# A change to a kernel

A Trainium2 kernel in Tile. Each change is traced through the code before it is run; then its result is given, and at the end why.

## The inputs

The reference program's inputs, by name, type and shape:

~~~text
L0_attn_x: float32 [8, 1024, 256]
L0_attn_Mq: float32 [256, 512]
L0_attn_Mk: float32 [256, 512]
L0_attn_Mv: float32 [256, 256]
L0_ffn_w_gate: float32 [704, 256]
L0_ffn_w_up: float32 [704, 256]
L0_ffn_w_down: float32 [256, 704]
L1_attn_w_qkv: float32 [256, 768]
L1_attn_b_qkv: float32 [768]
L1_attn_g_q: float32 [16]
L1_attn_be_q: float32 [16]
L1_attn_g_k: float32 [16]
L1_attn_be_k: float32 [16]
L1_attn_w_proj: float32 [256, 256]
L1_attn_b_proj: float32 [256]
L1_ffn_W: float32 [256, 256]
L1_ffn_b: float32 [256]
L1_ffn_R: float32 [8, 256]
L1_ffn_A: float32 [8, 16, 256]
L1_ffn_B: float32 [8, 256, 16]
~~~

## The kernel

This version passes the check below. Parts that the changes do not touch are left out, as marked.

~~~python
from contextlib import ExitStack, contextmanager
import concourse.bass as bass
import concourse.tile as tile
from concourse import mybir
from concourse.masks import make_identity
from concourse._compat import with_exitstack
F32 = mybir.dt.float32
AF = mybir.ActivationFunctionType
ALU = mybir.AluOpType
# ... lines 10 to 18 stand in the diff
        self.over = False
        self.advance()
    def advance(self):
        try:
# ... lines 23 to 91 stand in the diff
    ctx: ExitStack,
    tc: tile.TileContext,
    x_in: bass.AP,
    mq: bass.AP,
    mk: bass.AP,
    mv: bass.AP,
# ... lines 98 to 114 left out
):
    nc = tc.nc
    B, C, D = x_in.shape
    NT = C // P
    KD = D // P
    H0, K0 = 8, 64
    V0 = D // H0
    NPR = H0 // 2
    FF = w_gate.shape[0]
    BLK = 16
    FCH = [(i * P, min(P, FF - i * P)) for i in range((FF + P - 1) // P)]
    NF = len(FCH)
    HALF = FF // 2
    H1, HD = 16, 16
    NG, HG = 4, 4
    W = HG * HD
    E = ffn_rT.shape[1]
    ER = ffn_aT.shape[1]
    RK = ER // E
    const = ctx.enter_context(tc.tile_pool(name="const", bufs=1))
    work = ctx.enter_context(tc.tile_pool(name="work", bufs=2))
    psum = ctx.enter_context(tc.tile_pool(name="psum", bufs=1, space=PSUM))
    acc_bank = psum.tile([P, 512], F32, name="acc")
    rings, turn = {}, {}
    @contextmanager
    def banks(pairs, singles):
        with tc.tile_pool(name="banks", bufs=1, space=PSUM, reuse_waits="tile") as pool:
            rings["u"] = [pool.tile([P, 2, 512], F32, name=f"pair{i}") for i in range(pairs)]
# ... lines 143 to 145 left out
    clock = Clock()
# ... lines 147 to 151 left out
        return take_bank("u")
    def psum_m():
        return take_bank("m")
    def flat(t):
        return t.rearrange("p a b -> p (a b)")
# ... lines 157 to 165 stand in the diff
        x = work.tile([P, NT, D], F32, tag="x", name=f"x_{b}", bufs=3)
        xv = x_in[b].rearrange("(n p) d -> p n d", p=P)
        for h in range(2):
            s = slice(h * NT // 2, (h + 1) * NT // 2)
            nc.sync.dma_start(out=x[:, s, :], in_=xv[:, s, :])
        return x
    xs = {0: load_x(0)}
    carry = []
    blocks = {}
    ready = {}
    ident = const.tile([P, P], F32, name="ident")
    make_identity(nc, ident)
    neg_half = const.tile([P, 64], F32, name="neg_half")
    nc.vector.memset(neg_half, -0.5)
    order = const.tile([P, E], F32, name="order")
    for e in range(E):
        nc.vector.memset(order[:, e : e + 1], float(E - e))
    def load_kxn(src, name):
        k, n = src.shape
        t = const.tile([P, k // P, n], F32, name=name)
        nc.sync.dma_start(out=t, in_=src.rearrange("(c p) n -> p c n", p=P))
        return t
    mv_sb = load_kxn(mv, "mv_sb")
    mq_sb = load_kxn(mq, "mq_sb")
    mk_sb = load_kxn(mk, "mk_sb")
    def rsqrt(dst, n, step=16):
        for c in range(0, n, step):
            w = min(step, n - c)
            yield 0, 0
            nc.gpsimd.tensor_tensor(
                dst[:, c : c + w], dst[:, c : c + w], neg_half[:, :w], ALU.pow
            )
# ... lines 198 to 247 stand in the diff
        blocks = T.rearrange("p (b k) -> p b k", k=BLK)
        def spread(r):
            return r[:rows, :nb].unsqueeze(2).to_broadcast([rows, nb, BLK])
        def small(tag):
            return work.tile([P, 64], F32, tag=f"q_{tag}", name=f"q_{tag}_{name}", bufs=3)
# ... lines 253 to 256 left out
        if exact:
            r_ = work.tile([P, 64], F32, tag="q_r", name=f"q_r_{name}", bufs=1)[:rows, :nb]
            nc.vector.tensor_scalar(m_, s_, 1.0 / 6.0, None, ALU.mult)
            nc.vector.scalar_tensor_tensor(r_, m_, -4.0, s_, ALU.mult, ALU.add)
            nc.vector.scalar_tensor_tensor(r_, m_, -2.0, r_, ALU.mult, ALU.add)
            nc.vector.scalar_tensor_tensor(s_, r_, 1.0 / 6.0, m_, ALU.mult, ALU.add)
            nc.vector.tensor_scalar(s_, s_, 1e-12, None, ALU.max)
        else:
            nc.vector.tensor_scalar(s_, s_, 1.0 / 6.0, 1e-12, ALU.mult, ALU.max)
        nc.vector.reciprocal(m_, s_)
        yield 0, n / 700
        c = w3([P, NF * P], f"q_c_{name}")
        K = c[:rows, :n]
# ... lines 270 to 283 stand in the diff
    def before_attention0(b, res):
        v = w8([P, NT, D], f"v0_{b}")
        res["v"] = v
        def rest():
            while "xnT" not in res:
                yield LAG
            xnT = res["xnT"]
            for t2 in range(0, NT, 2):
                while res["tiles"] < t2 + 2:
                    yield LAG
                yield 1.7, 0
                pv = psum_m()
                for i in range(2):
                    t = t2 + i
                    for c in range(KD):
                        nc.tensor.matmul(
                            pv[:, i * D : (i + 1) * D],
                            xnT[:, c, t * P : (t + 1) * P],
                            mv_sb[:, c, :],
                            start=(c == 0),
                            stop=(c == KD - 1),
                        )
                nc.scalar.copy(v[:, t2 : t2 + 2, :].rearrange("p t d -> p (t d)"), pv)
            while b == 1 and blocks[0] < NT - 1:
                yield LAG
# ... lines 309 to 316 stand in the diff
        pp = psum_m()
        ppv = pp.rearrange("p (r t) -> p r t", r=NPR)
        for pr in range(NPR):
            for c in range(KD):
                nc.tensor.matmul(
                    ppv[:, pr, :],
                    w[:, c, pr * P : (pr + 1) * P],
                    xnT[:, c, blk * P : (blk + 1) * P],
                    start=(c == 0),
                    stop=(c == KD - 1),
                )
        dst = w3([P, NPR, P], f"qk0_{b}_{blk}_{which}")
        res[blk, which] = dst
        if which == 0:
            nc.scalar.activation(dst, ppv, AF.Copy, scale=1.0 / float(K0) ** 0.5)
        else:
            nc.scalar.copy(dst, ppv)
# ... lines 334 to 339 left out
    def attention0(b, res, halves=False):
# ... lines 341 to 345 left out
        def scores(n):
# ... lines 347 to 349 left out
            for hi in range(2):
                r = slice(hi * K0, (hi + 1) * K0)
                k = res[blk, 1 if j % 2 == hi else 2]
# ... lines 353 to 359 left out
            nm = work.tile([P, 1], F32, tag="nm0", name=f"nm0_{b}_{n}", bufs=4)
            nc.vector.tensor_reduce(nm, s, AX.XY, ALU.max, negate=True)
            ex = w_ex(f"ex0_{b}_{n}")
            z = work.tile([P, 1], F32, tag="z0", name=f"z0_{b}_{n}", bufs=4)
            nc.scalar.activation(ex, s, AF.Exp, bias=nm, accum_out=z)
            exs[n], zs[n] = ex, z
        def weights(n):
            j = n % H0
# ... lines 368 to 374 stand in the diff
            p, t = divmod(blk, 2)
            if n % (2 * H0) == 0:
                acc[p] = acc_bank.rearrange("p (t h n) -> p t h n", t=2, h=2)
            po, ex, vz = acc[p], exs.pop(n), vzs.pop(n)
            for h in range(H0):
                nc.tensor.matmul(
                    po[(h % 4) * V0 : (h % 4 + 1) * V0, t, h // 4, :],
                    vz[:, h, :],
# ... lines 383 to 387 left out
        def finish(p):
            oT = work.tile([P, 512], F32, tag="oT", name=f"oT0_{b}_{p}", bufs=1)
            nc.scalar.copy(oT, acc[p].rearrange("p t h n -> p (t h n)"))
            def rest():
                pt = psum_m()
                for i in range(4):
                    nc.tensor.transpose(
                        pt[:, i * P : (i + 1) * P], oT[:, i * P : (i + 1) * P], ident
                    )
                two = x[:, 2 * p : 2 * p + 2, :].rearrange("p t d -> p (t d)")
                nc.vector.tensor_tensor(two, two, pt, ALU.add)
                ready[b] = 2 * p + 2
# ... lines 400 to 404 left out
        rest = None
        for n in range(0, N, 2):
            blk, j = divmod(n, H0)
            blocks[b] = blk
            spent = 0.0
# ... lines 410 to 412 left out
            scores(n + 1)
            weights(n)
            if j in (0, 2) and blk + 1 < NT:
                project0(b, res, blk + 1, j // 2)
                spent += 1.7
# ... lines 418 to 423 stand in the diff
            if rest is not None:
                rest()
                rest = None
                spent += 0.5
            if n >= 2:
                rest = before(n)
            yield spent
        def last():
            weights(N - 1)
            carry.insert(0, before(N))
        carry.append(last)
    wgT = const.tile([P, KD, FF], F32, name="wgT")
    wuT = const.tile([P, KD, FF], F32, name="wuT")
    wdT = const.tile([P, NF, D], F32, name="wdT")
    def prepare_fp4_weights():
        def rows_of(src, dst, nm):
            for i0, i1 in ((0, 2), (2, 4), (4, 5), (5, 6)):
# ... lines 441 to 448 left out
                yield from fp4(wq, n * D, rows, f"{nm}_{i0}", exact=True)
                yield 0.44, 0
                pt = psum_m().rearrange("p (c n) -> p c n", c=KD)
                for i in range(n):
                    for c in range(KD):
                        nc.tensor.transpose(
                            pt[:, c, i * P : i * P + rows],
                            wq[:rows, i * D + c * P : i * D + (c + 1) * P],
                            ident[:rows, :rows],
                        )
                nc.scalar.copy(dst[:, :, r0 : r0 + n * rows], pt[:, :, : n * rows])
        def down_rows(i):
            wq = w4([P, NF * P], f"wd_{i}")
            nc.sync.dma_start(out=wq[:, :FF], in_=w_down[i * P : (i + 1) * P, :])
            nc.gpsimd.memset(wq[:, FF:], 0.0)
            yield from fp4(wq, FF, P, f"wd_{i}", exact=True)
# ... lines 465 to 471 stand in the diff
        for f0, f1 in ((0, 4), (4, 6)):
            yield 0.11 * (f1 - f0), 0
            pt = psum_m()
            for f in range(f0, f1):
                nc.tensor.transpose(
                    pt[:, (f - f0) * P : (f - f0 + 1) * P], src[:, f * P : (f + 1) * P], ident
                )
            nc.scalar.copy(
                dst[:, f0:f1, :], pt[:, : (f1 - f0) * P].rearrange("p (f t) -> p f t", t=P)
            )
    def feedforward0(b, done):
        x = xs[b]
# ... lines 484 to 497 stand in the diff
            pt = psum_m()
            for i in range(2 * KD):
# ... lines 500 to 506 stand in the diff
        def product(xqT, i, wT, f):
            s = psum_m()
            for c in range(KD):
                nc.tensor.matmul(
                    s[:, :HALF],
                    xqT[:, i, c, :],
                    wT[:, c, f * HALF : (f + 1) * HALF],
                    start=(c == 0),
                    stop=(c == KD - 1),
                )
            return s[:, :HALF]
        def one(t):
# ... lines 519 to 535 stand in the diff
                part = h[:, f * HALF : (f + 1) * HALF]
                nc.vector.tensor_tensor(part, part, s, ALU.mult)
            yield from fp4(h, FF, P, f"h_{nm}")
            hT = big([P, NF, P], f"hT_{nm}")
            yield from transpose_ff(hT, h)
            yield LAG
            yield 2.6, 0.4
            po = psum_m()
            for f in range(NF):
                nc.tensor.matmul(
                    po[:, :D], hT[:, f, :], wdT[:, f, :], start=(f == 0), stop=(f == NF - 1)
# ... lines 547 to 557 stand in the diff
    bproj_sb = const.tile([P, D], F32, name="bproj_sb")
    bffn_sb = const.tile([P, D], F32, name="bffn_sb")
    bv_sb = const.tile([P, KD], F32, name="bv_sb")
    gb_sb = const.tile([P, 2, 2, HD], F32, name="gb_sb")
    wT_sb = const.tile([P, KD, D], F32, name="wT_sb")
    arT_sb = const.tile([P, KD, ER + E], F32, name="arT_sb")
    bT_sb = const.tile([ER, D], F32, name="bT_sb")
    def load_layer1_weights():
        nc.sync.dma_start(out=wqkv_sb, in_=w_qkv.rearrange("(c p) n -> p c n", p=P))
        nc.sync.dma_start(out=wproj_sb, in_=w_proj.rearrange("(c p) n -> p c n", p=P))
        nc.sync.dma_start(
            out=bqk_sb.rearrange("p s n -> p (s n)"), in_=b_qkv[: 2 * D].partition_broadcast(P)
        )
        nc.sync.dma_start(out=bproj_sb, in_=b_proj.partition_broadcast(P))
        nc.sync.dma_start(out=bffn_sb, in_=ffn_b.partition_broadcast(P))
        nc.sync.dma_start(out=bv_sb, in_=b_qkv[2 * D :].rearrange("(c p) -> p c", p=P))
        for i, (g, be) in enumerate(((g_q, be_q), (g_k, be_k))):
# ... lines 575 to 591 left out
    def prepare_layer1():
        load_layer1_weights()
        for c in range(KD):
            yield 0, 1.2
            center(wqkv_sb[:, c, : 2 * D], 2 * H1, f"w{c}")
# ... lines 597 to 599 left out
        pb = psum_m()
        for c in range(KD):
            rows = w4([P, P], f"bv_{c}")
            nc.vector.tensor_scalar(
                rows, ident, 0.0, bv_sb[:, c : c + 1], ALU.mult, ALU.add
            )
            nc.tensor.matmul(
                pb[:, :D], rows, wproj_sb[:, c, :], start=(c == 0), stop=(c == KD - 1)
            )
# ... lines 609 to 615 stand in the diff
        for t in (k_aug, *v_aug):
            nc.gpsimd.memset(t, 0.0)
            nc.gpsimd.memset(t[:, :, :, HD : HD + 1], 1.0)
    heads_done = {}
    group_done = {"values": 0}
    group = {}
    def heads_T(dst, src, t4):
        pt = psum_m()
        for i in range(4):
            nc.tensor.transpose(
                pt[:, i * P : (i + 1) * P],
                src[:, t4 + i].rearrange("p h d -> p (h d)"),
                ident,
            )
        nc.scalar.copy(dst[:, t4 * P : (t4 + 4) * P], pt)
    def prepare_group(b, g, res):
        G = b * NG + g
        nm = f"{b}_{g}"
        while "xnT" not in res or group_done["values"] < G - 2:
            yield LAG
        xnT = res["xnT"]
# ... lines 637 to 639 left out
        for t2 in range(0, NT, 2):
            while res["tiles"] < t2 + 2:
# ... lines 642 to 683 left out
        for s, dst in ((1, k_aug), (0, qa)):
            part = qk[:, :, s, :].rearrange("p t (h d) -> p t h d", h=HG)
            gain, bias = (
# ... lines 687 to 693 left out
        for dst, dT in ((k_aug, kT), (qa, qT)):
# ... lines 695 to 699 left out
        group[G] = (kT, qT)
    def maxima(G):
# ... lines 702 to 711 left out
        for s in range(32):
            t, half, hp = s // 4, s // 2 % 2, s % 2
            pms = []
            for i in range(2):
                h = 2 * hp + i
                r = slice(h * 32, (h + 1) * 32)
                pm = psum_m()
# ... lines 719 to 725 left out
                pms.append((h, pm))
            for h, pm in pms:
                nc.vector.tensor_reduce(
                    mx[:, half, t, h : h + 1], pm, AX.X, ALU.max, negate=True
                )
            if s % 16 == 15:
# ... lines 732 to 737 stand in the diff
                heads_T(group[G][1], q_aug[G % 2], s // 19 * 4)
    def attention1(b, o):
        exs = {}
        def scores(G, s):
            kT, qT = group[G]
            half, t, i = s // 16, s // 2 % 8, 1 - s % 2
            ex = w_ex(f"ex1_{G}_{s}")
            for k in range(2):
                h = 2 * i + k
                r = slice(h * 32, (h + 1) * 32)
                su = psum_m()
# ... lines 749 to 754 left out
                )
                nc.scalar.activation(ex[:, k, :], su, AF.Exp)
                exs[h] = ex[:, k, :]
        def values(G, half, t, exs):
# ... lines 759 to 765 stand in the diff
                    stop=(t == NT - 1),
                    skip_group_check=True,
                )
            if t < NT - 1:
                return None
            group_done["values"] += half
            oT = work.tile([P, 512], F32, tag="oT", name=f"oT1_{G}_{half}", bufs=1)
            nc.vector.tensor_copy(oT, acc_bank)
            return G, half, oT
        def give(G, half, oT):
            g = G % NG
            pt = psum_m()
            for i in range(4):
                nc.tensor.transpose(
                    pt[:, i * P : (i + 1) * P], oT[:, i * P : (i + 1) * P], ident
                )
            ptv = pt.rearrange("p (t h d) -> p t h d", t=4, h=HG)
# ... lines 783 to 794 left out
        for g in range(NG):
            G = b * NG + g
            more = G + 1 < B * NG
            nxt = maxima(G + 1) if more else iter(())
            for i in range(16):
                spent = 0.0
                next(nxt, None)
                scores(G, 2 * i)
                if carry:
                    carry.pop(0)()
                    spent += 0.7
                if out_of is not None:
                    give(*out_of)
                    out_of = None
                    spent += 0.5
                if i == 9 and more:
                    heads_T(group[G + 1][1], q_aug[(G + 1) % 2], 0)
                    spent += 0.5
                if i == 2 and put_off:
                    heads_T(group[G][1], q_aug[G % 2], 4)
                    spent += 0.5
# ... lines 816 to 821 stand in the diff
            next(nxt, None)
            put_off = True
        def last():
            out_of = values(*behind)
            def rest():
                give(*out_of)
# ... lines 828 to 836 stand in the diff
            yield 0.44, 0
            pt = psum_m()
            for i in range(2):
                for c in range(KD):
                    nc.tensor.transpose(
                        pt[:, (i * KD + c) * P : (i * KD + c + 1) * P],
                        o[:, t2 + i, c * P : (c + 1) * P],
                        ident,
                    )
            oT = w3([P, 2, KD, P], f"oTTs_{b}_{t2}")
            nc.scalar.copy(oT.rearrange("p t c n -> p (t c n)"), pt)
            yield LAG
            yield 1.7, 0.7
            po = psum_m()
            for i in range(2):
                for c in range(KD):
                    nc.tensor.matmul(
                        po[:, i * D : (i + 1) * D],
                        oT[:, i, c, :],
                        wproj_sb[:, c, :],
                        start=(c == 0),
                        stop=(c == KD - 1),
                    )
# ... lines 860 to 907 stand in the diff
        def first_largest(dst, src):
            nc.vector.tensor_reduce(m, src, AX.X, ALU.max)
            nc.vector.tensor_tensor(dst, src, spread(m), ALU.is_equal)
            nc.vector.tensor_tensor(dst, dst, order_b, ALU.mult)
# ... lines 912 to 980 stand in the diff
    def main_of(b):
        n, x, done = nrm[b], xs[b], {}
# ... lines 983 to 993 stand in the diff
        xs[1] = load_x(1)
        main = main_of(0)
        interleave(
            clock,
            attention0(0, pre[0], halves=True),
            [
# ... lines 1000 to 1044 stand in the diff
    L1_attn_w_proj, L1_attn_b_proj, L1_ffn_W, L1_ffn_b, L1_ffn_R, L1_ffn_A, L1_ffn_B,
):
    import numpy as np
    import concourse.bacc as bacc
    from concourse.bass_utils import run_bass_kernel_spmd
    A, Bw = np.asarray(L1_ffn_A), np.asarray(L1_ffn_B)
    e, rk, d = A.shape
    ins = {
        "x": L0_attn_x, "mq": L0_attn_Mq, "mk": L0_attn_Mk, "mv": L0_attn_Mv,
# ... lines 1054 to 1057 left out
        "ffn_wT": np.asarray(L1_ffn_W).T, "ffn_b": L1_ffn_b, "ffn_rT": np.asarray(L1_ffn_R).T,
        "ffn_aT": A.reshape(e * rk, d).T,
# ... lines 1060 to 1063 left out
    for name, a in ins.items():
        a = np.ascontiguousarray(a)
        arrays[f"in_{name}_dram"] = a
        args.append(
            nc.dram_tensor(
# ... lines 1069 to 1071 left out
    shape = np.asarray(L0_attn_x).shape
    args.append(nc.dram_tensor("out_0_dram", shape, F32, kind="ExternalOutput").ap())
# ... lines 1074 to 1078 left out
~~~

## The check

Each version is built for the chip and then run in the instruction-level simulator with its race detector on. The run must end, and the outputs must be finite and agree with the reference within bounds. A version can fail by a data race, a semaphore race, a deadlock, NaN or inf, wrong values, a read of memory that it has not written, or a refusal by the build. The simulator fills memory that was never written with NaN and refuses most reads of bytes that still belong to an earlier tile. Tile gives a tile its slot at its first write; tiles of one tag take their slots in the order in which the code first writes them, while other ready work may be reordered; a deadlock over slots is found when the kernel is built. The race detector takes semaphore waits and drains, with what follows from them, as order. Queue order serves between TensorE's matmuls and transposes, except in the row-tile case below; on another engine it does not order a compute instruction's write after an earlier compute instruction's read, whatever the distance. It also counts as data races, when nothing orders them, two engines on one PSUM bank and 32-partition quadrant, reads included; two matmuls from different row tiles of one tiling mode into one bank and quadrant; and two Pool instructions in which different Q7 cores both read or both write the same 16 partitions, the cores being counted from each operand's start partition. A wait on an engine's compute instruction covers its earlier compute instructions. Most reads of SBUF or PSUM bytes last written under another tensor's name are refused, padding included.

## Change 1, to the kernel above

~~~diff
--- before.py
+++ after.py
@@ -10,9 +10,9 @@
 AX = mybir.AxisListType
 PSUM = bass.MemoryType.PSUM
 P = 128
-LAG = None
+SOON, LAG = 1, 2
 class Clock:
-    step = 0
+    time = 0
 class Thread:
     def __init__(self, clock, gen):
         self.clock, self.gen = clock, gen
@@ -23,69 +23,91 @@
             self.cost = next(self.gen)
         except StopIteration:
             self.over = True
-        self.since = self.clock.step
+        self.since = self.clock.time
     def ready(self):
-        while not self.over and self.cost is LAG and self.clock.step > self.since:
+        while not self.over:
+            if isinstance(self.cost, Streams):
+                yield from self.cost.ready()
+                if not self.cost.over():
+                    return
+            elif isinstance(self.cost, tuple):
+                yield self
+                return
+            elif self.clock.time < self.since + self.cost:
+                return
             self.advance()
-        return not self.over and self.cost is not LAG
-def together(clock, gens, width):
-    todo, live = list(gens), []
-    while todo or live:
-        while todo and len(live) < width:
-            live.append(Thread(clock, todo.pop(0)))
-        moved = False
-        for t in list(live):
-            if t.ready():
-                yield t.cost
-                t.advance()
-                moved = True
-        left = [t for t in live if not t.over]
-        if not moved and len(left) == len(live):
-            yield LAG
-        live = left
+class Streams:
+    def __init__(self, clock, gens, width):
+        self.clock, self.todo, self.live, self.width = clock, list(gens), [], width
+    def over(self):
+        self.live = [t for t in self.live if not t.over]
+        return not self.todo and not self.live
+    def ready(self):
+        while not self.over():
+            while self.todo and len(self.live) < self.width:
+                self.live.append(Thread(self.clock, self.todo.pop(0)))
+            for t in self.live:
+                yield from t.ready()
+            if not any(t.over for t in self.live):
+                return
 class Side:
     def __init__(self, clock, gen, total, first, last):
         self.thread = Thread(clock, gen)
         self.left = list(total)
         self.plan(first, last)
-    def plan(self, first, last, keep=False):
+    def plan(self, first, last, keep=False, ahead=0):
         self.first, self.last, self.keep = first, last, keep
+        self.rank = last - ahead
         return self
-    def piece(self):
-        self.left = [max(0.0, a - c) for a, c in zip(self.left, self.thread.cost)]
-        self.thread.advance()
+    def piece(self, thread):
+        self.left = [max(0.0, a - c) for a, c in zip(self.left, thread.cost)]
+        thread.advance()
 def interleave(clock, main, sides, pace=0.0):
     sides = sorted(sides, key=lambda s: s.last)
-    for step, spent in enumerate(main):
-        clock.step += 1
-        room = []
-        for r in range(2):
-            need, demand = 0.0, 0.0
-            for s in sides:
-                demand += s.left[r]
-                need = max(need, demand / max(1, s.last - step))
-            room.append(need)
-        room[0] += pace - spent
-        room[1] = max(room[1], 1.6)
-        for s in sides:
-            while step >= s.first and s.thread.ready():
-                cost = s.thread.cost
-                if any(c > 0 and c / 2 > r for c, r in zip(cost, room)):
+    urgent = sorted(sides, key=lambda s: s.rank)
+    step = -1
+    room, later, left = [0.0, 0.0], 0.8, 0.0
+    for spent in main:
+        clock.time += 1
+        if spent is None:
+            room = [-1.0, min(0.0, room[1]) + later]
+        else:
+            step += 1
+            room, owed = [], max(-0.7, min(0.0, left))
+            for r in range(2):
+                need, demand = 0.0, 0.0
+                for s in sides:
+                    demand += s.left[r]
+                    need = max(need, demand / max(1, s.last - step))
+                room.append(need)
+            room[0] = max(room[0] + pace, 1.5) - spent + owed
+            room[1] = max(room[1], 2.0)
+            later = 0.4 * room[1]
+            room[1] -= later
+        def fits(t):
+            return not any(c > 0 and c / 2 > r for c, r in zip(t.cost, room))
+        for s in urgent:
+            while step >= s.first:
+                t = next((t for t in s.thread.ready() if fits(t)), None)
+                if t is None:
                     break
-                room = [r - c for c, r in zip(cost, room)]
-                s.piece()
+                room = [r - c for c, r in zip(t.cost, room)]
+                s.piece(t)
+        if spent is not None:
+            left = room[0]
     for s in sides:
         if not s.keep:
             finish(clock, s)
 def finish(clock, side):
     while not side.thread.over:
-        if side.thread.ready():
-            side.piece()
+        t = next(side.thread.ready(), None)
+        if t is None:
+            clock.time += 1
         else:
-            clock.step += 1
+            side.piece(t)
 COSTS = (
-    (1.8, 6.8), (66.3, 65.2), (7.0, 4.1), (25.2, 19.0), (12.0, 6.8), (4.9, 27.5), (28.8, 44.8),
-    (0.5, 4.2),
+    (1.8, 4.8), (66.3, 43.8), (7.0, 4.1), (8.6, 2.8), (16.6, 14.8), (12.0, 4.8), (4.9, 16.4),
+    (28.8, 44.8), (0.5, 4.2),
 )
 @with_exitstack
 def transformer_kernel(
@@ -157,9 +179,9 @@
     def w_ex(name):
         return work.tile([P, 2, 512], F32, tag="ex", name=name, bufs=4)
     def w3(shape, name):
-        return work.tile(shape, F32, tag="w3", name=name, bufs=9)
+        return work.tile(shape, F32, tag="w3", name=name, bufs=12)
     def w4(shape, name):
-        return work.tile(shape, F32, tag="w4", name=name, bufs=7)
+        return work.tile(shape, F32, tag="w4", name=name, bufs=6)
     def w8(shape, name):
         return work.tile(shape, F32, tag="w8", name=name, bufs=4)
     def load_x(b):
@@ -198,50 +220,61 @@
             if c // step % 2 == 1:
                 yield LAG
         yield LAG
-    def normalised(dst, x, t0, name):
+    def normalised(dst, x, name):
         yield 0, 1.2
         stats = work.tile([P, 2, 6], F32, tag="ln_stats", name=f"st_{name}", bufs=4)
         mv = work.tile([P, 2, 2], F32, tag="ln_mv", name=f"mv_{name}", bufs=4)
         for i in range(2):
-            nc.vector.bn_stats(stats[:, i, :], x[:, t0 + i, :])
+            nc.vector.bn_stats(stats[:, i, :], x[:, i, :])
             nc.vector.bn_aggr(mv[:, i, :], stats[:, i, :])
         rstd = work.tile([P, 2], F32, tag="ln_rstd", name=f"rs_{name}", bufs=4)
         nc.gpsimd.tensor_scalar(rstd, mv[:, :, 1], 1e-5, None, ALU.add)
         nc.gpsimd.tensor_tensor(rstd, rstd, neg_half[:, :2], ALU.pow)
+        shift = work.tile([P, 2], F32, tag="ln_shift", name=f"sh_{name}", bufs=4)
+        nc.gpsimd.tensor_tensor(shift, mv[:, :, 0], rstd, ALU.mult)
+        nc.gpsimd.tensor_scalar(shift, shift, -1.0, None, ALU.mult)
         yield LAG
-        yield 0, 0.5
+        yield 0, 0
         for i in range(2):
-            nc.vector.tensor_scalar(
-                dst[:, i, :], x[:, t0 + i, :], mv[:, i, 0:1], rstd[:, i : i + 1],
-                ALU.subtract, ALU.mult,
-            )
-        yield LAG
+            nc.scalar.activation(
+                dst[:, i, :], x[:, i, :], AF.Identity,
+                bias=shift[:, i : i + 1], scale=rstd[:, i : i + 1],
+            )
+        yield SOON
+    def normalised_T(dst, x, name, row=None):
+        xn = w3([P, 2, D], f"xn_{name}")
+        yield from normalised(xn, x, name)
+        yield 0.44, 0
+        pt = psum_m().rearrange("p (c t) -> p c t", c=KD)
+        for i in range(2):
+            for c in range(KD):
+                nc.tensor.transpose(
+                    pt[:, c, i * P : (i + 1) * P], xn[:, i, c * P : (c + 1) * P], ident
+                )
+        nc.scalar.copy(dst, pt)
+        if row is not None:
+            nc.gpsimd.tensor_tensor(x, x, row.unsqueeze(1).to_broadcast([P, 2, D]), ALU.add)
     def layernorm_T(x, name, res, row=None, done=None, width=2):
         xnT = w8([P, KD, C], f"xnT_{name}")
         res["xnT"], res["tiles"] = xnT, 0
         def two(t0):
             while done is not None and done.get("tiles", 0) < t0 + 2:
                 yield LAG
-            xn = w3([P, 2, D], f"xn_{name}_{t0}")
-            yield from normalised(xn, x, t0, f"{name}_{t0}")
-            yield 0.44, 0
-            pt = psum_m().rearrange("p (c t) -> p c t", c=KD)
-            for i in range(2):
-                for c in range(KD):
-                    nc.tensor.transpose(
-                        pt[:, c, i * P : (i + 1) * P], xn[:, i, c * P : (c + 1) * P], ident
-                    )
-            nc.scalar.copy(xnT[:, :, t0 * P : (t0 + 2) * P], pt)
-            if row is not None:
-                nc.gpsimd.tensor_tensor(
-                    x[:, t0 : t0 + 2, :],
-                    x[:, t0 : t0 + 2, :],
-                    row.unsqueeze(1).to_broadcast([P, 2, D]),
-                    ALU.add,
-                )
+            if len(x.shape) == 2:
+                part = w3([P, 2, D], f"xp_{name}_{t0}")
+                nc.sync.dma_start(
+                    out=part,
+                    in_=x[t0 * P : (t0 + 2) * P, :].rearrange("(n p) d -> p n d", p=P),
+                )
+                yield LAG
+            else:
+                part = x[:, t0 : t0 + 2, :]
+            yield from normalised_T(
+                xnT[:, :, t0 * P : (t0 + 2) * P], part, f"{name}_{t0}", row
+            )
             yield LAG
             res["tiles"] += 2
-        yield from together(clock, [two(t0) for t0 in range(0, NT, 2)], width)
+        yield Streams(clock, [two(t0) for t0 in range(0, NT, 2)], width)
     def fp4(t, n, rows, name, exact=False):
         nb = n // BLK
         T = t[:rows, :n]
@@ -270,14 +303,13 @@
         nc.vector.scalar_tensor_tensor(
             blocks, blocks, 1.0 - 2.0**-22, spread(rec), ALU.mult, ALU.mult
         )
-        yield LAG
+        yield SOON
         yield 0, 0
         nc.scalar.activation(K, T, AF.Abs, scale=2.0**22)
-        yield LAG
-        yield 0, n / 1200
-        nc.vector.tensor_scalar(K, K, 1.5 * 2.0**22, None, ALU.max)
-        yield 0, n / 600
-        nc.vector.tensor_tensor(T, T, K, ALU.add)
+        yield SOON
+        yield 0, 0
+        nc.gpsimd.tensor_scalar(K, K, 1.5 * 2.0**22, None, ALU.max)
+        nc.gpsimd.tensor_tensor(T, T, K, ALU.add)
         nc.gpsimd.tensor_tensor(T, T, K, ALU.subtract)
         nc.gpsimd.tensor_tensor(blocks, blocks, spread(sc), ALU.mult)
         yield LAG
@@ -309,8 +341,8 @@
             for i in range(2):
                 yield 1.7, 0
                 project0(b, res, 0, i)
-        norm = layernorm_T(xs[b], f"a0_{b}", res, width=1 if b == 1 else 2)
-        yield from together(clock, [norm, rest()], 2)
+        norm = layernorm_T(xs.get(b, x_in[b]), f"a0_{b}", res, width=1 if b == 1 else 2)
+        yield Streams(clock, [norm, rest()], 2)
     def project0(b, res, blk, which):
         xnT = res["xnT"]
         w = mk_sb if which else mq_sb
@@ -368,7 +400,7 @@
             rz = work.tile([P, 1], F32, tag="rz0", name=f"rz0_{b}_{n}", bufs=4)
             nc.vector.reciprocal(rz, zs.pop(n))
             vz = work.tile([P, H0, V0], F32, tag="vz", name=f"vz_{b}_{n}", bufs=4)
-            nc.vector.tensor_scalar(vz, v[:, :, j * V0 : (j + 1) * V0], rz, None, ALU.mult)
+            nc.scalar.activation(vz, v[:, :, j * V0 : (j + 1) * V0], AF.Copy, scale=rz)
             vzs[n] = vz
         def values(n):
             blk, j = divmod(n, H0)
@@ -418,6 +450,8 @@
             if halves:
                 yield spent
                 spent = 0.0
+            else:
+                yield None
             if carry:
                 carry.pop(0)()
                 spent += 0.5
@@ -465,7 +499,7 @@
             yield from transpose_ff(wdT[:, :, i * P : (i + 1) * P], wq)
         weights_done["fp4"] = False
         parts = [rows_of(w_gate, wgT, "wg"), rows_of(w_up, wuT, "wu"), down_rows(0), down_rows(1)]
-        yield from together(clock, parts, 2)
+        yield Streams(clock, parts, 2)
         weights_done["fp4"] = True
     weights_done = {}
     def transpose_ff(dst, src):
@@ -484,14 +518,14 @@
         big = w4 if b == 0 else w3
         res = {}
         begun = {"tiles": 0}
-        ahead = 0 if b == 0 else 1
+        ahead = 3
         done["tiles"] = 0
         def quantised(t2):
             while begun["tiles"] < t2 - ahead or ready.get(b, 0) < t2 + 2:
                 yield LAG
             nm = f"{b}_{t2}"
-            xq = big([P, 2, D], f"xq_{nm}")
-            yield from normalised(xq, x, t2, f"f0_{nm}")
+            xq = w3([P, 2, D], f"xq_{nm}")
+            yield from normalised(xq, x[:, t2 : t2 + 2, :], f"f0_{nm}")
             xq = xq.rearrange("p i d -> p (i d)")
             yield from fp4(xq, 2 * D, P, f"x_{nm}")
             yield 0.44, 0
@@ -500,7 +534,7 @@
                 nc.tensor.transpose(
                     pt[:, i * P : (i + 1) * P], xq[:, i * P : (i + 1) * P], ident
                 )
-            xqT = big([P, 2, KD, P], f"xqT_{nm}")
+            xqT = w3([P, 2, KD, P], f"xqT_{nm}")
             nc.scalar.copy(xqT.rearrange("p i c t -> p (i c t)"), pt)
             yield LAG
             res[t2] = xqT
@@ -519,17 +553,17 @@
             t2, i = t // 2 * 2, t % 2
             while t2 not in res or begun["tiles"] < t or not weights_done.get("fp4"):
                 yield LAG
-            if i == 1:
-                yield LAG
             nm = f"{b}_{t}"
-            yield 2.4, 0
-            begun["tiles"] += 1
             xqT = res[t2]
-            h = big([P, NF * P], f"h_{nm}")
-            nc.gpsimd.memset(h[:, FF:], 0.0)
             for f in range(2):
+                yield 1.2, 0
+                if f == 0:
+                    begun["tiles"] += 1
+                    h = big([P, NF * P], f"h_{nm}")
+                    nc.gpsimd.memset(h[:, FF:], 0.0)
                 s = product(xqT, i, wgT, f)
                 nc.scalar.activation(h[:, f * HALF : (f + 1) * HALF], s, AF.Silu)
+            yield SOON
             for f in range(2):
                 yield 1.2, 0.5
                 s = product(xqT, i, wuT, f)
@@ -547,11 +581,9 @@
                 )
             nc.vector.tensor_tensor(x[:, t, :], x[:, t, :], po[:, :D], ALU.add)
             done["tiles"] += 1
-        def quantised_all():
-            for t2 in range(0, NT, 2):
-                yield from quantised(t2)
-        tiles = together(clock, [one(t) for t in range(NT)], 2 if b == 0 else 3)
-        yield from together(clock, [quantised_all(), tiles], 2)
+        tiles = beside([one(t) for t in range(NT)], 3 if b == 0 else 4)
+        pairs = beside([quantised(t2) for t2 in range(0, NT, 2)], 2)
+        yield Streams(clock, [tiles, pairs], 2)
     wqkv_sb = const.tile([P, KD, 3 * D], F32, name="wqkv_sb")
     wproj_sb = const.tile([P, KD, D], F32, name="wproj_sb")
     bqk_sb = const.tile([P, 2, D], F32, name="bqk_sb")
@@ -609,7 +641,7 @@
         nc.vector.tensor_tensor(bproj_sb, bproj_sb, pb[:, :D], ALU.add)
     q_aug = [const.tile([P, NT, HG, 32], F32, name=f"q_aug{i}") for i in range(2)]
     k_aug = const.tile([P, NT, HG, 32], F32, name="k_aug")
-    v_aug = [const.tile([P, NT, HG, 32], F32, name=f"v_aug{i}") for i in range(3)]
+    v_aug = [const.tile([P, NT, HG, 20], F32, name=f"v_aug{i}") for i in range(3)]
     def init_pads():
         for t in q_aug:
             nc.gpsimd.memset(t, 0.0)
@@ -732,6 +764,8 @@
                 put(s // 16 * 4)
             yield
     def maxima_alone(G):
+        while G not in group:
+            yield LAG
         for s, _ in enumerate(maxima(G)):
             yield 0.9, 1.4
             if s in (18, 31):
@@ -759,7 +793,7 @@
             va = v_aug[G % 3]
             for h in range(HG):
                 nc.tensor.matmul(
-                    acc_bank[h * 32 : (h + 1) * 32, :],
+                    acc_bank[h * 32 : h * 32 + 20, :],
                     va[:, t, h, :],
                     exs[h],
                     start=(t == 0),
@@ -816,6 +850,7 @@
                 yield spent
                 next(nxt, None)
                 scores(G, 2 * i + 1)
+                yield None
                 if behind is not None:
                     out_of = values(*behind)
                 behind = (G, i // 8, i % 8, dict(exs))
@@ -828,9 +863,10 @@
                 heads_done[b] = True
             carry.insert(0, rest)
         carry.append(last)
-    def after_attention1(b, o):
+    projected_tiles = [{"tiles": 0} for _ in range(B)]
+    def project1(b, o):
         x = xs[b]
-        done = {"tiles": 0}
+        done = projected_tiles[b]
         while b not in heads_done:
             yield LAG
         def projected(t2):
@@ -860,48 +896,55 @@
             two = x[:, t2 : t2 + 2, :].rearrange("p t d -> p (t d)")
             nc.vector.tensor_tensor(two, two, po, ALU.add)
             done["tiles"] += 2
-        proj = together(clock, [projected(t2) for t2 in range(0, NT, 2)], 2)
-        yield from together(clock, [proj, feedforward1(b, done)], 2)
-    def feedforward1(b, done):
+        yield Streams(clock, [projected(t2) for t2 in range(0, NT, 2)], 2)
+    def feedforward1(b):
+        yield Streams(clock, [four_tiles(b, t4) for t4 in range(0, NT, 4)], 2)
+    def four_tiles(b, t4):
         x = xs[b]
-        res = {}
-        while done["tiles"] < NT:
+        nm = f"{b}_{t4}"
+        T4 = 4
+        gh = w3([P, T4, E, RK], f"gh_{nm}")
+        G = work.tile([P, T4, E], F32, tag="gate", name=f"gate_{nm}")
+        xnTs = {}
+        def two(i2):
+            t2 = t4 + i2
+            while projected_tiles[b]["tiles"] < t2 + 2:
+                yield LAG
+            xnT = w3([P, KD, 2 * P], f"f1T_{b}_{t2}")
+            xnTs[i2] = xnT
+            yield from normalised_T(xnT, x[:, t2 : t2 + 2, :], f"f1_{b}_{t2}", bffn_sb)
             yield LAG
-        yield from layernorm_T(x, f"f1_{b}", res, bffn_sb)
-        xnT = res["xnT"]
-        gh = w4([P, NT, E, RK], f"gh_{b}")
-        G = work.tile([P, NT, E], F32, tag="gate", name=f"gate_{b}", bufs=1)
-        for t2 in range(0, NT, 2):
             yield 0.9, 0
             pav = psum_m()[:, : 2 * (ER + E)].rearrange("p (t n) -> p t n", t=2)
             for i in range(2):
                 for c in range(KD):
                     nc.tensor.matmul(
                         pav[:, i, :],
-                        xnT[:, c, (t2 + i) * P : (t2 + i + 1) * P],
+                        xnT[:, c, i * P : (i + 1) * P],
                         arT_sb[:, c, :],
                         start=(c == 0),
                         stop=(c == KD - 1),
                     )
             nc.scalar.copy(
-                gh[:, t2 : t2 + 2].rearrange("p t e r -> p t (e r)"), pav[:, :, :ER]
-            )
-            nc.scalar.copy(G[:, t2 : t2 + 2, :], pav[:, :, ER:])
+                gh[:, i2 : i2 + 2].rearrange("p t e r -> p t (e r)"), pav[:, :, :ER]
+            )
+            nc.scalar.copy(G[:, i2 : i2 + 2, :], pav[:, :, ER:])
+        yield Streams(clock, [two(0), two(2)], 2)
         def col(tag):
-            return work.tile([P, NT], F32, tag=f"g_{tag}", name=f"g_{tag}_{b}", bufs=1)
+            return work.tile([P, T4], F32, tag=f"g_{tag}", name=f"g_{tag}_{nm}")
         def table(tag):
-            return work.tile([P, NT, E], F32, tag=f"g_{tag}", name=f"g_{tag}_{b}", bufs=1)
+            return work.tile([P, T4, E], F32, tag=f"g_{tag}", name=f"g_{tag}_{nm}")
         def spread(t):
-            return t.unsqueeze(2).to_broadcast([P, NT, E])
-        order_b = order.unsqueeze(1).to_broadcast([P, NT, E])
+            return t.unsqueeze(2).to_broadcast([P, T4, E])
+        order_b = order.unsqueeze(1).to_broadcast([P, T4, E])
         m, r = col("m"), col("r")
-        yield LAG
-        yield 0, 0.6
+        yield SOON
+        yield 0, 0.3
         nc.vector.tensor_reduce(m, G, AX.X, ALU.max)
         nc.vector.tensor_tensor(G, G, spread(m), ALU.subtract)
         nc.scalar.activation(G, G, AF.Exp)
-        yield LAG
-        yield 0, 0.7
+        yield SOON
+        yield 0, 0.4
         nc.vector.tensor_reduce(r, G, AX.X, ALU.add)
         nc.vector.reciprocal(r, r)
         nc.vector.tensor_tensor(G, G, spread(r), ALU.mult)
@@ -912,69 +955,67 @@
             nc.vector.tensor_reduce(m, dst, AX.X, ALU.max)
             nc.vector.tensor_tensor(dst, dst, spread(m), ALU.is_equal)
         k1, k2, rest = table("k1"), table("k2"), table("rest")
-        yield 0, 1.3
+        yield 0, 0.7
         first_largest(k1, G)
-        yield 0, 1.5
+        yield 0, 0.8
         nc.vector.scalar_tensor_tensor(rest, k1, -2.0, G, ALU.mult, ALU.add)
         first_largest(k2, rest)
-        yield 0, 1.3
+        yield 0, 0.7
         nc.vector.tensor_tensor(k1, k1, k2, ALU.add)
         nc.vector.tensor_tensor(G, G, k1, ALU.mult)
         nc.vector.tensor_reduce(r, G, AX.X, ALU.add)
         nc.vector.tensor_scalar(r, r, 1e-6, None, ALU.add)
         nc.vector.reciprocal(r, r)
         nc.vector.tensor_tensor(G, G, spread(r), ALU.mult)
-        yield 0, 1.2
+        yield 0, 0.7
         rows = gh.rearrange("p t e r -> p (t e) r")
         nc.vector.tensor_tensor(
             rows,
             rows,
-            G.rearrange("p t e -> p (t e)").unsqueeze(2).to_broadcast([P, NT * E, RK]),
+            G.rearrange("p t e -> p (t e)").unsqueeze(2).to_broadcast([P, T4 * E, RK]),
             ALU.mult,
         )
-        yield LAG
-        ghT = w4([P, NT, P], f"ghT_{b}")
-        for t4 in range(0, NT, 4):
-            yield 0.44, 0
-            pt = psum_m()
-            for i in range(4):
-                nc.tensor.transpose(
-                    pt[:ER, i * P : (i + 1) * P],
-                    gh[:, t4 + i].rearrange("p e r -> p (e r)"),
-                    ident,
-                )
-            nc.scalar.copy(
-                ghT[:ER, t4 : t4 + 4, :].rearrange("p t n -> p (t n)"), pt[:ER, :]
-            )
+        yield SOON
+        yield 0.44, 0
+        ghT = w3([P, T4, P], f"ghT_{nm}")
+        pt = psum_m()
+        for i in range(T4):
+            nc.tensor.transpose(
+                pt[:ER, i * P : (i + 1) * P], gh[:, i].rearrange("p e r -> p (e r)"), ident
+            )
+        nc.scalar.copy(ghT[:ER].rearrange("p t n -> p (t n)"), pt[:ER, :])
         yield LAG
         ov = out[b].rearrange("(n p) d -> p n d", p=P)
-        for t2 in range(0, NT, 2):
+        for i2 in (0, 2):
+            t2 = t4 + i2
+            xnT = xnTs[i2]
             yield 2.6, 0.7
             po = psum_m()
             for i in range(2):
-                t = t2 + i
                 dst = po[:, i * D : (i + 1) * D]
                 for c in range(KD):
                     nc.tensor.matmul(
                         dst,
-                        xnT[:, c, t * P : (t + 1) * P],
+                        xnT[:, c, i * P : (i + 1) * P],
                         wT_sb[:, c, :],
                         start=(c == 0),
                         stop=False,
                     )
-                nc.tensor.matmul(dst, ghT[:ER, t, :], bT_sb, start=False, stop=True)
-            two = x[:, t2 : t2 + 2, :].rearrange("p t d -> p (t d)")
-            nc.vector.tensor_tensor(two, two, po, ALU.add)
+                nc.tensor.matmul(dst, ghT[:ER, i2 + i, :], bT_sb, start=False, stop=True)
+            two_ = x[:, t2 : t2 + 2, :].rearrange("p t d -> p (t d)")
+            nc.vector.tensor_tensor(two_, two_, po, ALU.add)
             nc.sync.dma_start(out=ov[:, t2 : t2 + 2, :], in_=x[:, t2 : t2 + 2, :])
     def run(gen):
         finish(clock, Side(clock, gen, (0, 0), 0, 1))
     def chain(*gens):
         for g in gens:
-            yield from g
+            yield Streams(clock, [g], 1)
+    def beside(gens, width):
+        yield Streams(clock, gens, width)
     def side(gen, parts, first, last):
         total = [sum(p[r] for p in parts) for r in range(2)]
         return Side(clock, gen, total, first, last)
-    C_LN, C_FF0, C_PREP, C_AFTER, C_PRE0, C_WEIGHTS, C_MAX, C_LAYER1 = COSTS
+    C_LN, C_FF0, C_PREP, C_PROJ, C_FFN1, C_PRE0, C_WEIGHTS, C_MAX, C_LAYER1 = COSTS
     pre = [dict() for _ in range(B)]
     nrm = [dict() for _ in range(B)]
     os_ = {}
@@ -983,11 +1024,16 @@
         f = feedforward0(b, done)
         ln = layernorm_T(x, f"a1_{b}", n, bproj_sb, done)
         g = prepare_group(b, 0, n)
+        parts = [side(f, [C_FF0], 0, 0), side(ln, [C_LN], 0, 0), side(g, [C_PREP], 0, 0)]
         if b == 0:
-            more = together(clock, [maxima_alone(0), prepare_group(0, 1, n)], 2)
-            parts = [C_FF0, C_LN, C_PREP, C_PREP, C_MAX]
-            return side(chain(f, ln, g, more), parts, 0, 0)
-        return side(together(clock, [f, ln, g], 3), [C_FF0, C_LN, C_PREP], 0, 0)
+            parts.append(side(maxima_alone(0), [C_MAX], 0, 0))
+            parts.append(side(prepare_group(0, 1, n), [C_PREP], 0, 0))
+        return parts
+    def plan(parts, first, *lasts, keep=False):
+        return [
+            p.plan(first, last, keep, ahead=20 * (i > 0))
+            for i, (p, last) in enumerate(zip(parts, lasts))
+        ]
     with banks(2, 3):
         run(before_attention0(0, pre[0]))
         init_pads()
@@ -1000,45 +1046,55 @@
                 side(prepare_fp4_weights(), [C_WEIGHTS], 0, 24),
                 side(prepare_layer1(), [C_LAYER1], 0, 40),
                 side(before_attention0(1, pre[1]), [C_PRE0], 0, 28),
-                main.plan(14, 90, keep=True),
+                *plan(main, 14, 74, keep=True),
             ],
             0.425,
         )
         xs[2] = load_x(2)
-        interleave(clock, attention0(1, pre[1], halves=True), [main.plan(0, 58)], 0.425)
+        ahead = main_of(1)
+        interleave(
+            clock,
+            attention0(1, pre[1], halves=True),
+            [*plan(main, 0, 14, 20, 32, 60, 62), *plan(ahead, 40, 150, keep=True)],
+            0.425,
+        )
+        main = ahead
     for b in range(B):
-        after = after_attention1(b - 1, os_[b - 1]) if b > 0 else None
-        if b + 1 < B:
+        last = b == B - 1
+        if 0 < b < B - 1:
+            if b + 1 not in xs:
+                xs[b + 1] = load_x(b + 1)
             main = main_of(b + 1)
-        if 0 < b < B - 1:
             with banks(2, 3):
                 interleave(
                     clock,
                     attention0(b + 1, pre[b + 1]),
-                    [side(after, [C_AFTER], 0, 28), main.plan(28, 66, keep=True)],
+                    [
+                        side(project1(b - 1, os_[b - 1]), [C_PROJ], 0, 12),
+                        *plan(main, 8, 84, keep=True),
+                    ],
                     0.85,
                 )
-            after = None
-            if b + 2 < B:
-                xs[b + 2] = load_x(b + 2)
         os_[b] = w8([P, NT, D], f"o1_{b}")
         sides = [
             side(prepare_group(b, 2, nrm[b]), [C_PREP], 0, 12),
             side(prepare_group(b, 3, nrm[b]), [C_PREP], 17, 28),
         ]
-        if after is not None:
-            sides.append(side(after, [C_AFTER], 0, 50))
-        if b + 1 < B:
+        if last:
+            sides.append(side(project1(b - 1, os_[b - 1]), [C_PROJ], 0, 16))
+        else:
             group1 = prepare_group(b + 1, 1, nrm[b + 1])
-            sides += [main.plan(0, 37), side(group1, [C_PREP], 49, 60)]
+            sides += [*plan(main, 0, 32, 40, 46), side(group1, [C_PREP], 48, 60)]
+        if b > 0:
+            sides.append(side(feedforward1(b - 1), [C_FFN1], 0, 62))
         if b + 2 < B:
-            sides.append(side(before_attention0(b + 2, pre[b + 2]), [C_PRE0], 40, 60))
+            sides.append(side(before_attention0(b + 2, pre[b + 2]), [C_PRE0], 30, 58))
         with banks(0, 7):
             interleave(clock, attention1(b, os_[b]), sides)
-            if b == B - 1:
+            if last:
                 while carry:
                     carry.pop(0)()
-                run(after_attention1(b, os_[b]))
+                run(chain(project1(b, os_[b]), feedforward1(b)))
 def kernel(
     L0_attn_x, L0_attn_Mq, L0_attn_Mk, L0_attn_Mv, L0_ffn_w_gate, L0_ffn_w_up, L0_ffn_w_down,
     L1_attn_w_qkv, L1_attn_b_qkv, L1_attn_g_q, L1_attn_be_q, L1_attn_g_k, L1_attn_be_k,
~~~

### Trace

1. Hunks in order.
- Clock and scheduler: `LAG = None` becomes `SOON, LAG = 1, 2`. `together` becomes `Streams`, and `Side` gains `rank`. `interleave` handles `None`.
- Pools: w3 goes from 9 to 12 bufs, w4 from 7 to 6.
- `normalised`: new tile `ln_shift`, and the affine moves to ScalarE.
- `layernorm_T`: a DRAM source is allowed.
- `fp4`: the max and add move to Pool.
- `attention0`: vz moves to ScalarE, and a `yield None` is added.
- `feedforward0`: xq and xqT go to w3, and the stream widths grow.
- `v_aug`: 32 becomes 20 columns, and the matmul output is 20 partitions.
- `maxima_alone`: waits for its group.
- `after_attention1`: split into `project1` and `feedforward1` over four tiles.
- `main_of`: returns several sides. The main loop is re-planned.

2. Scheduler: does every yielded value have a branch? `Thread.ready` handles `Streams`, a tuple, or a number through `self.since + self.cost`. Threads yield SOON, LAG, tuples or `Streams`. The `None` values come from `attention0` and `attention1`, which are mains, and `interleave` tests `spent is None`. The bare `yield` of `maxima` is consumed by `maxima_alone` or by `next(nxt, None)`. The first item of `attention0` cannot reach an unset list, because `room` is set beforehand. `finish` raises the time when nothing is ready, so numeric waits expire. Closed.

3. `normalised`: new = x*rstd + (-mean*rstd). The lines `shift = mean*rstd` and `*-1.0` run on Pool over SBUF. Each instruction covers 128 partitions from start 0, so each core reads what it wrote itself. ScalarE takes `bias=shift[:, i:i+1]` and `scale=rstd[:, i:i+1]`, both [P,1] SBUF operands, as the Trainium skill's ScalarE page allows (`func(scale * in + bias)`). The value equals (x-mean)*rstd up to rounding.

4. `row` add: `nc.gpsimd.tensor_tensor(x, x, row...)` writes x after ScalarE has read it. These are tracked Tile accesses on different engines, so a semaphore is generated. With a DRAM source `row` is None, so there is no Pool operand in DRAM.

5. DRAM source: `xs.get(b, x_in[b])` has two dimensions only where xs lacks b. With b=2, `xs[2] = load_x(2)` was done earlier. With b=3, started in `attention1(1)`, x_in[3] is read by DMA into a w3 tile of 2*D = 512 floats. The rearranged slice of 256 rows gives [128, 2, 256], which matches.

6. x ring of 3: `load_x(3)` comes at the start of b=2 and takes the slot of x_0. The last accesses of x_0 are in `feedforward1(0)`, a side of `attention1(1)` without keep, so `finish` runs it to its end before that. For b=2 the main is made after `load_x`. Closed.

7. `fp4` tail: K and T are SBUF tiles, so Pool can access them. The max, add, subtract and scale all start at partition 0 over the same rows. Values are unchanged: T + max(K, 1.5*2^22), minus K.

8. vz: Copy with `scale=rz`, a [P,1] operand, is v times rz. The output has the same shape [P, 8, 32].

9. `v_aug` of 20 columns: `init_pads` writes zeros and then column 16. Output partitions are h*32..h*32+19, so the quadrant starts 0, 32, 64, 96 stay. `tensor_copy(oT, acc_bank)` still reads 128 partitions. Who wrote 20..31 of each quadrant? `attention0` writes `po[(h % 4) * V0 : ...]` with V0 = 32, all 128 partitions and both column halves, under the same tile `acc_bank`. The data are finite and first_mm clears bits, not data (the Trainium skill's PSUM page). The transposes put those rows into columns 20..31 of each head, and the useful ones are 0..16. The reading lines of `give` are left out, but the old columns 17..31 held only zeros from padding. Closed.

10. w8, four slots. In `attention0(1)`: v0_0 (until the carried `last`), v0_1, xnT_a0_1, xnT_a1_0, so 4. The first phase takes only the feed-forward, because `zip` with the single last 74 stops after one part. In `attention1(0)` from step 30: o1_0, xnT_a1_1, xnT_a0_2, v0_2, plus xnT_a1_0 until group 3 is made. `maxima(3)` needs group 3 at step 32, and v0_2 is written several lags after step 30. In `attention0(2)`: o1_0, xnT_a1_1, v0_2, xnT_a0_2, so 4. This fits.

11. w4, six slots: `one` is now three wide for b=0, with h and hT. At worst that is 6, while xq, xqT, gh and ghT have left w4. An h releases once its transposes reach hT, and hT releases after six matmuls, so no thread needs a third tile. Other w4 users exist in omitted lines, so a slot cycle is possible but not shown. The w3 tiles of four_tiles: gh, xnT twice, xn twice, ghT, so at most 6 per stream. Two streams give up to 12 with other users beside them, but the two streams are staggered by cost.

12. Space: w3 +3*3072 = 9216, w4 -4096, v_aug 3*8*4*12*4 = -4608. The net is +512 bytes plus the small shift and gate tiles. The total cannot be formed from the printed lines.

13. `main_of(0)` puts `prepare_group(0,0)` and `prepare_group(0,1)` in separate sides, both ungated (`group_done["values"] < G - 2` is false for 0 and 1). Both use the single k_aug. Could group 1 write k_aug between group 0's write and its `heads_T`? Before, `chain` kept them apart. Now ranks 12 and 42 serve group 0 first in every step, and group 1 gets leftover room behind the feed-forward, group 0 and the maxima. Both need the last layer-norm tiles, so they could come close. The lines 642 to 683, 687 to 693 and 695 to 699, which hold the yields and any gate, are left out. The suspicion stays open: wrong kT, finite values, if the order happens.

14. `four_tiles`: `two` fills gh and G for i2 = 0 and 2 inside one `Streams`, which ends before the `tensor_reduce` on G. Both xnT tiles are complete. `project1(b)` sets tiles per pair, and `feedforward1` waits on them. The DVE op on G and Exp are ordered by Tile. ghT is written and read on `[:ER]` only.

15. PSUM: `psum_m` use stays allocate, write and evacuate without a yield in the new code. `po` of `normalised_T` and the gate matmuls each evacuate at once, so ring reuse is ordered.

16. Weighing: no fault is certain on the printed lines. The open risks are k_aug shared by groups 0 and 1 (wrong values), then the slots of w4 and w3. The riskiest new access that closes is the read of acc partitions 20..31, closed by the full writes through `po[(h % 4) * V0 ...]`. The forecast is a pass with moderate confidence.

Verdict before the run: it passes the check (chance of passing: 57 in 100).

### Result

The version passed the check.

## Why change 1 passed

A near version deadlocked:

~~~text
DeadlockException: Deadlock detected!
Tile h_2_5_8751 (needed by I-8752, InstMemset from kernel.py::563) is waiting for a slot of tag 'w3' of pool 'work' (bufs=11); all of that tag's slots are held by h_2_2_8308, h_2_3_8609, h_2_4_8705, xn_a1_2_0_8692, xn_f1_0_0_8419, xn_f1_0_2_8421, xn_f1_0_4_8435, xn_f1_0_6_8437, xqT_2_2_7892, xqT_2_4_8261, xq_2_6_8491.
If the tiles on a line above must be live at the same time, raise bufs= for their tag or give some of them another tag.
  line 1130, in kernel: with tile.TileContext(nc) as tc:
~~~

From that version to this one:

~~~diff
--- before.py
+++ after.py
@@ -180,7 +180,7 @@
         return work.tile([P, 2, 512], F32, tag="ex", name=name, bufs=4)
     def w3(shape, name):
-        return work.tile(shape, F32, tag="w3", name=name, bufs=11)
+        return work.tile(shape, F32, tag="w3", name=name, bufs=12)
     def w4(shape, name):
-        return work.tile(shape, F32, tag="w4", name=name, bufs=7)
+        return work.tile(shape, F32, tag="w4", name=name, bufs=6)
     def w8(shape, name):
         return work.tile(shape, F32, tag="w8", name=name, bufs=4)
~~~

The tightest place is tag `w3` while `feedforward0(2)`, `layernorm_T` for `a1_2` and `feedforward1(0)` run together as sides of `attention1(1)`. For b > 0, `big = w4 if b == 0 else w3` puts h and hT into w3, up to four tiles of `one` wide.

The near version has `bufs=11`. Its message lists exactly 11 holders: three h, two xqT, one xq, `xn_a1_2_0` and four `xn_f1_0_*`. `h_2_5` waits for a slot at the `InstMemset`, matching `nc.gpsimd.memset(h[:, FF:], 0.0)`. Likely those holders could be released only by work ordered behind this first write or needing a further w3 slot; the message does not print that chain.

This version differs only in `bufs=12` for w3 and 6 instead of 7 for w4. The twelfth slot gives `h_2_5` a place, and the build finds an order. Six w4 slots suffice, as the pass shows; the change moved xq, xqT, gh and ghT away.

The deciding rule, from the message and the stated behaviour of Tile, is that a tile needs a free slot of its tag at its first write.

On a chip. No chip run of this version is shown, and a pass in the simulator leaves that open.

The trace in hindsight. For w3, step 11 leaned on cost, not on a full count. Step 11 says "the two streams are staggered by cost"; the near run holds `xn_f1_0_0`, `_2`, `_4` and `_6` at once, so both streams were live. It also never counts the w3 tiles h and hT of b > 0. Its "at most 6" per stream is loose: gh, two f1T and two xn make 5, and ghT comes after the xn.

Step 15's "`po` of `normalised_T`" is `pt`.

Steps 9, 12 and 13 touch left-out lines. The pass settles the slots, the space and, for the built schedule, the `k_aug` doubt of step 13.

To carry over. When tiles move into a shared tag and more generators run side by side, count the tag's holders across all the sides live in that phase, batch by batch, and do not let pacing costs stand in for a limit on live tiles.
